# A change to a kernel

A Trainium2 kernel in raw Bass. Each change is traced through the code before it is run; then its result is given, and at the end why.

## The inputs

From the reference program:

~~~python
kernel_name = 'mk_gnn_resnorm_d2_gnn_r8_408538'
_drawn_inputs = setup_inputs
def setup_inputs(seed: int=0):
    np.random.seed(seed)
    _w = jnp.asarray
    def _rec_inputs():
        import jax
        import jax.numpy as jnp
        _gk = jax.random.key(seed)
        x = -0.000202 + 1 * jax.random.normal(jax.random.fold_in(_gk, 1), (12500, 128), jnp.float32)
        src = jax.random.randint(jax.random.fold_in(_gk, 2), (200000,), 0, 12500, jnp.int32)
        dst = jnp.minimum((12500 * jax.random.uniform(jax.random.fold_in(_gk, 3), (200000,)) ** 2.0).astype(jnp.int32), 99999)
        _o = jnp.argsort(dst, stable=True)
        src = src[_o]
        dst = dst[_o]
        return (x, src, dst)
    x, src, dst = _rec_inputs()
    def _L0_gnn_setup():
        import jax, jax.numpy as jnp
        import numpy as np
        N_NODES = 6250
        N_EDGES = 100000
        D = 128
        L = 3
        key = jax.random.key(seed)
        ks = jax.random.split(key, 8)
        h = jax.random.normal(ks[0], (N_NODES, D), dtype=jnp.float32)
        src = jax.random.randint(ks[1], (N_EDGES,), 0, N_NODES, dtype=jnp.int32)
        dst = jax.random.randint(ks[2], (N_EDGES,), 0, N_NODES, dtype=jnp.int32)
        w_scale = 0.05
        W1 = jax.random.normal(ks[3], (L, D, D), dtype=jnp.float32) * w_scale
        b1 = jnp.zeros((L, D), dtype=jnp.float32)
        W2 = jax.random.normal(ks[4], (L, D, D), dtype=jnp.float32) * w_scale
        b2 = jnp.zeros((L, D), dtype=jnp.float32)
        eps = jnp.zeros((L,), dtype=jnp.float32)
        return {'h': h, 'src': src, 'dst': dst, 'W1': W1, 'b1': b1, 'W2': W2, 'b2': b2, 'eps': eps}
    _L0_gnn_all = _L0_gnn_setup()
    _L0_gnn_in = {k: v for k, v in _L0_gnn_all.items() if k in ('W1', 'b1', 'W2', 'b2', 'eps')}
    del _L0_gnn_all
    def _L1_gnn_setup():
        import jax, jax.numpy as jnp
        import numpy as np
        N_NODES = 2500
        N_EDGES = 80000
        CHANNEL = 128
        LEAKY_ALPHA = 0.2
        key = jax.random.key(seed)
        k_h, k_w, k_a, k_s, k_d = jax.random.split(key, 5)
        C = CHANNEL
        h = jax.random.normal(k_h, (N_NODES, C), dtype=jnp.float32)
        w = jax.random.normal(k_w, (2 * C, C), dtype=jnp.float32) * np.sqrt(2.0 / (3 * C))
        a = jax.random.normal(k_a, (C, 1), dtype=jnp.float32) * np.sqrt(2.0 / (C + 1))
        src = jax.random.randint(k_s, (N_EDGES,), 0, N_NODES, dtype=jnp.int32)
        dst = jax.random.randint(k_d, (N_EDGES,), 0, N_NODES, dtype=jnp.int32)
        return {'h': h, 'w': w, 'a': a, 'src': src, 'dst': dst}
    _L1_gnn_all = _L1_gnn_setup()
    _L1_gnn_in = {k: v for k, v in _L1_gnn_all.items() if k in ('w', 'a')}
    del _L1_gnn_all
    return {'x': x, 'src': src, 'dst': dst, 'L0_gnn_W1': _L0_gnn_in['W1'], 'L0_gnn_b1': _L0_gnn_in['b1'], 'L0_gnn_W2': _L0_gnn_in['W2'], 'L0_gnn_b2': _L0_gnn_in['b2'], 'L0_gnn_eps': _L0_gnn_in['eps'], 'L1_gnn_w': _L1_gnn_in['w'], 'L1_gnn_a': _L1_gnn_in['a']}
def setup_inputs(seed=0):
    import zlib
    import numpy as np
    out = dict(_drawn_inputs(seed))
    spreads = {'L0_gnn_b1': (0.0, 0.1), 'L0_gnn_b2': (0.0, 0.1), 'L0_gnn_eps': (0.0, 2.0)}
    factors = {'L1_gnn_w': 4.339, 'L1_gnn_a': 4.181}
    for name, (base, spread) in spreads.items():
        noise = np.random.default_rng([zlib.crc32(name.encode()), seed]).standard_normal(out[name].shape)
        drawn = base * np.exp(spread * noise) if base else spread * noise
        out[name] = jnp.asarray(drawn.astype(out[name].dtype))
    for name, factor in factors.items():
        out[name] = (out[name] * factor).astype(out[name].dtype)
    return out
~~~

## The kernel

This version passes the check below. Parts that the changes do not touch are left out, as marked.

~~~python
from contextlib import ExitStack
import numpy as np
import concourse.bass as bass
from concourse import mybir
from concourse.alu_op_type import AluOpType as ALU
f32 = mybir.dt.float32
bf16 = mybir.dt.bfloat16
i32 = mybir.dt.int32
i16 = mybir.dt.int16
ACT = mybir.ActivationFunctionType
AX = mybir.AxisListType.X
PE_E, DVE_E, SP_E = mybir.EngineType.PE, mybir.EngineType.DVE, mybir.EngineType.SP
P = 128
D = 128
N = 12500
E = 200000
LAYERS = 3
C = 4
W = C * P
CHUNKS = -(-N // P)
# ... lines 21 to 25 left out
WINS = CHUNKS
ROWS = -(-E // P)
TPI = 16
HALF = TPI // 2
T = -(-(ROWS + WINS - 1) // TPI) * TPI
TURNS = T // TPI
GROUPS = T // HALF
RG = -(-T // P)
QROWS = RG * P
QPAD = QROWS * P
QUAD = 4
QUADS = TPI // QUAD
PAIRS = TPI // 2
BANKS = 4
PW = D + 1
ROW = PW + D
NEG_SLOPE = 0.2
LN_EPS = 1e-5
EP = 125
EC = E // EP
PP, PC = 112, 116
HI = CHUNKS
# ... lines 48 to 65 left out
KINDS = WINS + 1
# ... lines 67 to 69 left out
assert EP * EC == E and QROWS >= T and PP * PC == QPAD - E
assert QROWS == T and LAPS * LAP == T
assert T2 * P >= E and T2 <= QROWS and T2 % TPI == 0 and TAIL == RING and TPI == IN_HAND * QUAD
FIRST_A = LAYERS * T2
FIRST_B = FIRST_A + T
E_FULL = E // (P * P)
E_MORE = (E - E_FULL * P * P) // P
E_REST = E - (E_FULL * P + E_MORE) * P
assert E_FULL == RG - 1
class Count:
    def __init__(self, eng, sem):
        self.eng, self.sem, self.base, self.k, self.outer = eng, sem, 0, 0, []
    def add(self, ins):
        ins.then_inc(self.sem, 1)
        self.k += 1
    def wait(self):
        self.eng.wait_ge(self.sem, self.base + self.k)
# ... lines 87 to 93 left out
def gnn(nc, x, src, dst, w1, b1, w2, b2, eps, w, a, out):
    ctx = ExitStack()
    with ctx:
        def sb(name, shape, dt):
            return ctx.enter_context(nc.sbuf_tensor(name, shape, dt))
        def sem(name):
            return ctx.enter_context(nc.semaphore(name))
# ... lines 101 to 103 left out
        edge_src = nc.dram_tensor("edge_src", (QROWS, P), i32).ap()
        edge_dst = nc.dram_tensor("edge_dst", (QROWS, P), i32).ap()
# ... lines 106 to 108 left out
        rel_rows = nc.dram_tensor("rel_rows", (QROWS, P), i16).ap()
        lo_rows = nc.dram_tensor("lo_rows", (QROWS, P), i16).ap()
# ... lines 111 to 114 left out
        x1_of = nc.dram_tensor("x1_of", (QROWS, P, D), f32).ap()
        agg = sb("agg", [P, CHUNKS * D], f32)
        big = sb("big", [P, CHUNKS * PW], f32)
        q_rows = big[:, :]
        def per_tile(at, dt=f32):
            return big[:, at:at + QROWS].bitcast(dt).rearrange("p (r e) -> p r e", r=RG)
        def per_tile16(at):
            return big[:, at:at + QROWS // 2].bitcast(i16).rearrange("p (r e) -> p r e", r=RG)
        g_dst = per_tile(0, i32)
        g_rel = per_tile(QROWS)
        g_rel16 = per_tile16(2 * QROWS)
        g_src = per_tile(5 * QROWS // 2, i32)
        g_srcf = per_tile(7 * QROWS // 2)
        g_lo = per_tile(9 * QROWS // 2, i32)
        g_lo16 = per_tile16(11 * QROWS // 2)
        assert 6 * QROWS <= CHUNKS * PW
        given_src = big[0:EP, 0:EC].bitcast(i32)
        given_dst = big[0:EP, EC:2 * EC + 1].bitcast(i32)
        given_bi = big[0:EP, 2 * EC + 1:3 * EC + 2].bitcast(i32)
        given_b = big[0:EP, 3 * EC + 2:4 * EC + 3]
        given_down = big[0:EP, 4 * EC + 3:5 * EC + 3]
        pad_at = 5 * EC + 3
        pad_src = big[0:PP, pad_at:pad_at + PC].bitcast(i32)
        pad_dst = big[0:PP, pad_at + PC:pad_at + 2 * PC].bitcast(i32)
        iota_i = big[:, pad_at + 2 * PC:pad_at + 2 * PC + 2 * P].bitcast(i32)
        e_at = pad_at + 2 * PC + 2 * P
        e_srcf = big[:, e_at:e_at + QROWS].rearrange("p (r e) -> p r e", r=RG)
        e_rel = big[:, e_at + QROWS:e_at + 2 * QROWS].rearrange("p (r e) -> p r e", r=RG)
        assert e_at + 2 * QROWS <= CHUNKS * PW
        hi_t = big[:, 0:T]
        lo_row = big[:, T:T + HALF * P].bitcast(i16).rearrange("p (s e) -> p s e", s=2)
        lo_hot = big[:, T + HALF * P:T + 2 * HALF * P].bitcast(bf16).rearrange("p (s e) -> p s e", s=2)
        misc = T + 2 * HALF * P
        chosen = big[:, misc:misc + HALF * HI].rearrange("p (j h) -> p j h", j=HALF)
        rden = big[:, misc + HALF * HI:misc + (HALF + 1) * HI]
        rden_at = misc + (HALF + 1) * HI
        rden_3 = big[:, rden_at:rden_at + 3 * HI // 2].bitcast(bf16).rearrange("p (k h) -> p k h", k=3)
        turn_at = rden_at + 3 * HI // 2
        rden_ones = big[:, turn_at:turn_at + 2 * TPI].rearrange("p (s k t) -> p s k t", s=2, k=2)
        scalars = big[:, turn_at + 2 * TPI:turn_at + 6 * TPI].rearrange("p (s k b t) -> p s k b t", s=2, k=2, b=2)
        away_at = turn_at + 6 * TPI
        away = big[:, away_at:away_at + 2 * P].rearrange("p (k n) -> p k n", k=2)
        rest_at = away_at + 2 * P
        rden_rest = big[:, rest_at:rest_at + HI]
        rden_rows = big[0:HI, rest_at + HI:rest_at + HI + P]
        assert rest_at + HI + P <= CHUNKS * PW
        src_t = sb("src_t", [P, T], i32)
        exp_rel = sb("exp_rel", [P, 4, TPI + T], f32)
        exp_t = exp_rel[:, 0, :]
        exp_neg = exp_rel[:, 1, :]
        rel_t = exp_rel[:, 2, TPI:TPI + T]
        rel_neg_t = exp_rel[:, 3, TPI:TPI + T]
        exp_rel_4 = exp_rel[:, :, :].rearrange("p (k b) t -> p k b t", k=2)
# ... lines 168 to 173 left out
        tile_win = hot_mem[0:1, QUAD * ROW:QUAD * ROW + QROWS].bitcast(i32)
        assert QUAD * ROW + QROWS <= 2 * T2
        span_at = 6 * QROWS
        span_away = [big[:, span_at + k * QUAD * 2 * P:span_at + (k + 1) * QUAD * 2 * P].rearrange("p (t n) -> p t n", t=QUAD)
                     for k in range(2)]
        assert span_at + 2 * QUAD * 2 * P <= CHUNKS * PW
        e_src = rows[:, 0:QROWS].bitcast(i32).rearrange("p (r e) -> p r e", r=RG)
        e_dst = rows[:, QROWS:2 * QROWS].bitcast(i32).rearrange("p (r e) -> p r e", r=RG)
        e_win = exp_rel[:, 2, 0:QROWS].rearrange("p (r e) -> p r e", r=RG)
        e_first = exp_rel[:, 3, 0:QROWS].rearrange("p (r e) -> p r e", r=RG)
        row_src_t = exp_rel[:, 0, 0:T2].bitcast(i32)
        row_rel_t = exp_rel[:, 1, 0:T2]
        mix = [exp_rel[:, 0, k * P:k * P + KINDS] for k in range(8)]
        mix_1 = [exp_rel[:, 1, k:k + 1] for k in range(12)]
        mix_idx = exp_rel[:, 1, 12:13].bitcast(i32)
        mix_now = exp_rel[:, 1, 14:16].bitcast(i32)
# ... lines 190 to 199 left out
        hot_t = work[:, 0:QUADS * W].rearrange("p (q e) -> p q e", q=QUADS)
# ... lines 201 to 226 left out
        mixed_rows = sb("mixed_rows", [P, 1], f32)
# ... lines 228 to 239 left out
        ones = piece(P)
        before = piece(P)
# ... lines 242 to 245 left out
        first_i = piece(WINS).bitcast(i32)
        first_f = piece(WINS)
        window_f = piece(WINS)
        place = piece(WINS)
        edge_hot = piece(WINS)
        edge_rank = piece(WINS)
        start = piece(WINS)
        last_i = piece(RG).bitcast(i32)
        last_f = piece(RG)
        below = piece(RG * WINS).rearrange("p (r b) -> p r b", r=RG)
        begun = piece(RG * (WINS - 1)).rearrange("p (r b) -> p r b", r=RG)
# ... lines 257 to 277 left out
        eps1 = sb("eps1", [P, LAYERS], f32)
# ... lines 279 to 287 left out
        ps = [psum[:, i, :] for i in range(8)]
        den_ps = ps[4][:, 0:HI]
        iota_ps = ps[7][:, 0:P]
        a_ps = ps[6][:, 0:PW]
        exp_ps = ps[5][:, 0:TPI]
        const_in = sem("const_in")
        zeroed = sem("zeroed")
        nodes_in = sem("nodes_in")
# ... lines 296 to 301 stand in the diff
        rel_out = sem("rel_out")
        lo_out = sem("lo_out")
        consts = sem("consts")
        ones_set = sem("ones_set")
        down_ready = sem("down_ready")
        down_summed = sem("down_summed")
        order_known = sem("order_known")
        starts_ready = sem("starts_ready")
# ... lines 310 to 315 left out
        counted = sem("counted")
        summed_b = sem("summed_b")
# ... lines 318 to 329 left out
        g_ready = sem("g_ready")
        g_flipped = sem("g_flipped")
        g_taken = sem("g_taken")
# ... lines 333 to 364 left out
        kept = sems("kept", QUADS)
# ... lines 366 to 407 left out
        def load_windows(first, engine, n=HALF, of=tile_win):
            _, values = nc.values_load_multi_w_load_instructions(
                of[0:1, ds(first, n)], engines=(engine,), min_val=0, max_val=WINS - 1,
# ... lines 411 to 440 left out
        def flip(eng, bank, rows_in, n):
            for c in range(n):
                ins = eng.transpose(bank[:, c * P:(c + 1) * P], rows_in(c), ident[:, :])
            return ins
        block = ctx.enter_context(nc.Block())
        @block.sync
        def _(sp):
            flat = "q e -> (q e)"
            sp.wait_ge(consts, PADS)
            for given, ours in ((dst, e_dst), (src, e_src)):
                n = E_FULL * P * P
                sp.dma_start(ours[:, 0:E_FULL, :], given[0:n].rearrange("(r p e) -> p r e", p=P, e=P)).then_inc(e_in, 16)
# ... lines 453 to 470 stand in the diff
                with sp.Fori(0, T2) as t:
                    sp.wait_ge(mix_moved, 32 * (t + 1))
                    for n, ours in enumerate((mixed_src, mixed_dst)):
                        sp.dma_start(ours[ds(t, 1), :].rearrange("o e -> e o"), mix_now[:, n:n + 1],
                                     allow_slow_non_contiguous=True).then_inc(mix_kept, 16)
                sp.wait_ge(mix_kept, 32 * T2)
                for mixed, ours in ((mixed_dst, e_dst), (mixed_src, e_src)):
# ... lines 478 to 483 stand in the diff
                sp.wait_ge(info_taken, 1)
                sp.dma_start(row_info, info_t[0:2 * RG, :]).then_inc(info_out, 16)
                sp.wait_ge(info_out, 16)
                sp.dma_start(row_wins.rearrange("o (k t) -> o k t", k=2),
                             row_info.rearrange("(o k r) p -> o k (r p)", o=1, k=2)[:, :, 0:T2]).then_inc(wins_in, 16)
            def stage(of, lane, group):
                sp.dma_start(idx_now[:, lane * HALF:(lane + 1) * HALF], of[:, ds(group * HALF, HALF)]).then_inc(staged[lane], 16)
# ... lines 491 to 510 left out
            def keep_quad(lap, q):
# ... lines 512 to 514 left out
                sp.dma_start(x1_of[ds(lap * LAP + q * QUAD, QUAD), :, :].rearrange("r e d -> e r d"),
                             wide_quads[at][:, :, PW:ROW]).then_inc(kept[q % QUADS], 16)
            def release(lap, q):
                sp.wait_ge(kept[q % QUADS], 16 * (lap * (LAP // TPI) + q // QUADS + 2))
# ... lines 519 to 528 left out
            def stage_and_keep():
                for k in range(QUADS):
# ... lines 531 to 533 left out
                    keep_lap(i, True)
                keep_lap(LAPS - 1, False)
            def store_g(stage_no, b):
                s = b % G_BUFS
                sp.wait_ge(g_rows_done, stage_no * BLOCKS + b + 1)
                sp.dma_start(table_block(table_g, b), g_rows[:, s, 0:n_chunks(b), :]).then_inc(table_out[s], 16)
            def load_x(b):
                for p, c, rows_of_x in x_rows(x, b):
                    sp.dma_start(x_in[p, b % 3, c, :], rows_of_x).then_inc(x_loaded[b % 3], 16)
            sp.wait_ge(g_taken, QUADS)
            stage_first()
            send_row_info()
            sp.wait_ge(info_taken, 2)
            sp.dma_start(tile_info, info_t[0:RG, :]).then_inc(info_out, 16)
            stage_ahead(0)
            for b in range(BLOCKS):
                store_g(0, b)
            sp.wait_ge(g_ready, 4)
            sp.dma_start(rel_rows.rearrange("(r p) e -> p r e", p=P), g_rel16).then_inc(rel_out, 16)
            sp.wait_ge(g_ready, 5)
            sp.dma_start(lo_rows.rearrange("(r p) e -> p r e", p=P), g_lo16).then_inc(lo_out, 16)
            stage_ahead(1)
# ... lines 556 to 572 left out
            for k in range(QUADS):
# ... lines 574 to 578 left out
            for q in range(QUADS):
# ... lines 580 to 582 left out
            with sp.Fori(0, TURNS - 1) as i:
                for q in range(QUADS):
# ... lines 585 to 594 left out
        def _(pool):
# ... lines 596 to 603 left out
            own.add(pool.iota(first_i[:, :], [[P, WINS]], base=0, channel_multiplier=0))
            own.add(pool.memset(pad_src, 0))
            own.add(pool.memset(pad_dst, NPAD))
            own.add(pool.memset(given_dst[:, EC:EC + 1], NPAD))
            pool.wait_ge(consts, PADS + 1)
            pool.wait_ge(ones_set, 1)
            own.add(pool.affine_select(out=before, in_=ones[:, :], compare_op=ALU.is_gt, fill=0.0,
                                       base=0, pattern=[[1, P]], channel_multiplier=-1))
# ... lines 612 to 620 stand in the diff
                    for n, table in enumerate((edge_src, edge_dst)):
                        pool.indirect_dma_start(out=table.rearrange("q (e o) -> (q e) o", o=1),
                                                out_offset=bass.IndirectOffsetOnAxis(ap=edge_place_i[0:EP, 0:1], axis=0),
                                                in_=edge_now[0:EP, n:n + 1], in_offset=None).then_inc(edge_moved, 16)
                    pool.wait_ge(edge_moved, 32 * (t + 1))
                pool.sem_inc(regrouped, 1)
                with pool.Fori(0, T2) as t:
                    pool.wait_ge(edge_placed, EC + t + 1)
                    stand_alone(pool)
                    for n, table in enumerate((edge_src, edge_dst)):
                        pool.indirect_dma_start(out=mix_now[:, n:n + 1], out_offset=None,
                                                in_=table.rearrange("q (e o) -> (q e) o", o=1),
                                                in_offset=bass.IndirectOffsetOnAxis(ap=mix_idx, axis=0)).then_inc(mix_moved, 16)
                    pool.wait_ge(mix_moved, 32 * (t + 1))
            def gather_edges(table, to, landed):
                for r in range(RG):
                    pool.indirect_dma_start(out=to[:, r, :], out_offset=None, in_=table,
                                            in_offset=bass.IndirectOffsetOnAxis(ap=row_i[:, r:r + 1], axis=0)) \
                        .then_inc(landed, 16)
            def gather(lane, j, table, wide):
# ... lines 641 to 643 left out
                pool.indirect_dma_start(out=to, out_offset=None, in_=table,
                                        in_offset=bass.IndirectOffsetOnAxis(ap=idx_now[:, at:at + 1], axis=0)) \
# ... lines 646 to 654 left out
                        stand_alone(pool)
                    gather(lane, j, table, wide)
            def gather_rows(no, table, wide):
                with pool.Fori(0, LAPS if no == LAYER_A else LAPS2) as i:
                    for lane in range(AHEAD):
                        gather_lane(no, i, lane, table, wide)
                if no != LAYER_A:
# ... lines 662 to 667 stand in the diff
            for l in range(1, LAYERS):
                for s in range(G_BUFS):
                    pool.wait_ge(table_out[s], 16 * l * len(range(s, BLOCKS, G_BUFS)))
                gather_rows(l, table_g, D)
            for k in range(BLOCKS + 1):
                if k < BLOCKS:
                    s = k % 3
# ... lines 675 to 688 left out
            def weigh_half(turn, h):
                pool.wait_ge(weight_ready, 2 * turn + h + 1)
                for j in HOT_POOL:
# ... lines 692 to 694 left out
                    pool.tensor_scalar(hot[:, j, :], iota_f[:, :], scalars[:, h, 1, 0, j:j + 1], scalars[:, h, 0, 0, j:j + 1],
                                       ALU.is_equal, ALU.mult).then_inc(hot_pool, 1)
            def fetch_half(group, h):
                pool.wait_ge(idx_ready, group + 1)
                stand_alone(pool)
                for k, j in enumerate(FETCHED):
                    pool.indirect_dma_start(out=rden_ones[:, h, 0, j:j + 1], out_offset=None, in_=table_r,
                                            in_offset=bass.IndirectOffsetOnAxis(ap=idx_now[:, h * FETCHES + k:h * FETCHES + k + 1], axis=0)) \
# ... lines 703 to 713 left out
        def _(act):
            act.wait_ge(zeroed, 1)
            act.dma_start(eps1[:, 0:LAYERS], eps.rearrange("(o l) -> o l", o=1).to_broadcast([P, LAYERS])).then_inc(const_in, 16)
            act.dma_start(a_row, a.rearrange("c o -> o c").to_broadcast([P, D])).then_inc(const_in, 16)
            act.dma_start(w_pq[:, :].rearrange("p (h c) -> p h c", h=2)[:, :, 0:D],
                          w.rearrange("(h f) c -> f h c", h=2)).then_inc(const_in, 16)
# ... lines 720 to 735 left out
            act.wait_ge(ones_set, 2)
            for b in range(BLOCKS):
                act.wait_ge(x_flipped, b + 1)
                act.activation(agg_block(b), ps[X_BANKS[b % len(X_BANKS)]][:, 0:n_chunks(b) * P], ACT.Copy,
                               scale=eps1[:, 0:1]).then_inc(agg_scaled, 1)
# ... lines 741 to 744 left out
            for l in range(LAYERS - 1):
                act.activation(w21[:, l, :], ps[6][:, l * D:(l + 1) * D], ACT.Copy)
                act.activation(agg_bias[:, l:l + 1], ps[6][:, 2 * D + l:2 * D + l + 1], ACT.Identity,
                               bias=b1_next[:, l:l + 1], scale=eps1[:, l + 1:l + 2])
# ... lines 749 to 755 left out
            def begin_next(stage_no, b):
                act.wait_ge(next_done, stage_no * BLOCKS + b + 1)
                act.activation(agg_block(b), ps[6 + b % 2][:, 0:n_chunks(b) * P], ACT.Identity,
                               bias=agg_bias[:, stage_no:stage_no + 1],
                               scale=eps1[:, stage_no + 1:stage_no + 2]).then_inc(agg_set, 1)
# ... lines 761 to 763 left out
            def one_hots(l):
                def distances(turn, q):
                    quad = turn * IN_HAND + q
                    act.wait_ge(hot_ready, 2 + l * QUADS2 + quad - 1)
                    for j in range(QUAD):
                        t = q * QUAD + j
                        ins = act.activation(span_away[q % 2][:, j, :], iota_w[:, :], ACT.Abs, bias=rel_now[:, t:t + 1])
                    ins.then_inc(span_ready, 1)
# ... lines 772 to 789 left out
            act.wait_ge(g_taken, 2 * QUADS)
# ... lines 791 to 831 left out
            def score_turn(i, last):
                exponentials(i)
                for j in range(PAIRS):
                    if not last and j % (PAIRS // 2) == 1:
                        h = j // (PAIRS // 2)
                        act.wait_ge(hot_t_ready, i * QUADS + 2 * h + 2)
                        load_rel(h, i + 1)
                    if j % 2 == 0:
                        act.wait_ge(score_ready, i * QUADS + j // 2 + 1)
# ... lines 841 to 895 left out
            for k in range(BLOCKS + 1):
                if k < BLOCKS:
                    deviation(BLOCKS + k, k % 3, n_chunks(k))
                if k >= 1:
# ... lines 900 to 904 left out
                    for c in range(n_chunks(b)):
                        ins = act.activation(norm[:, s, c, :], agg_chunk(b * C + c), ACT.Identity,
                                             bias=shift[:, s, c:c + 1], scale=rstd[:, s, c:c + 1])
                    ins.then_inc(out_ready, 1)
        @block.tensor
        def _(pe):
            pe.sem_inc(rows_used, USED)
            pe.sem_inc(den_added, 8)
            pe.wait_ge(ones_set, 1)
            pe.wait_ge(consts, CONSTS)
            pe.wait_ge(down_ready, 1)
            pe.matmul(ps[1][:, 0:1], ones[0:EP, :], steps_down[0:EP, :], start=True, stop=False)
            pe.matmul(ps[1][:, 0:1], ones, mixed_rows[:, :], start=False, stop=True).then_inc(down_summed, 1)
            pe.wait_ge(order_known, 1)
            with pe.If(pe.value_load(unordered[0:1, 0:1], min_val=0, max_val=2 * E) > 0):
                pe.wait_ge(starts_ready, 1)
                pe.matmul(ps[0][0:EP, 0:WINS], ones[0:EP, 0:EP], place[0:EP, :], start=True, stop=True).then_inc(starts_summed, 1)
                with pe.Fori(0, EC) as t:
                    pe.wait_ge(edge_hot_ready, t + 1)
                    pe.matmul(ps[1][0:EP, 0:WINS], before[0:EP, 0:EP], edge_hot[0:EP, :], start=True, stop=True)
                    pe.matmul(ps[2][0:EP, 0:WINS], ones[0:EP, 0:EP], edge_hot[0:EP, :], start=True, stop=True) \
                        .then_inc(edge_ranked, 1)
                pe.wait_ge(starts_ready, 2)
                pe.matmul(ps[3][:, 0:WINS], ones[0:1, :], place[0:1, :], start=True, stop=True).then_inc(starts_summed, 1)
            def flip_edges(no, of):
                for q in range(QUADS):
                    m = no * QUADS + q
                    if m >= BANKS:
                        pe.wait_ge(g_taken, m - BANKS + 1)
                    for r in range(4 * q, min(4 * q + 4, RG)):
                        ins = pe.transpose(ps[m % BANKS][:, (r - 4 * q) * P:(r - 4 * q + 1) * P], of[:, r, :], ident[:, :])
                    ins.then_inc(g_flipped, 1)
            pe.wait_ge(g_ready, 1)
# ... lines 938 to 950 stand in the diff
                pe.transpose(ps[5][:, l * P:(l + 1) * P], w2_first[:, l, :], ident[:, :]).then_inc(w2_flipped, 1)
            pe.wait_ge(b2_ready, 1)
            for l in range(LAYERS - 1):
                pe.wait_ge(w2_taken, l + 1)
                pe.matmul(ps[6][:, l * D:(l + 1) * D], w2_flat[:, l, :], w1_next[:, l, :], start=True, stop=True)
# ... lines 956 to 966 stand in the diff
            pe.wait_ge(info_taken, 2)
            pe.wait_ge(w21_taken, LAYERS - 1)
            def row_of(t, wide):
                return slots[:, t, 0:wide]
            def sum_rows(no):
                with pe.Fori(0, RINGS2) as i:
                    for t in range(RING):
# ... lines 974 to 980 left out
                        ins = pe.matmul(sums_at(q, t % QUAD), ring[:, t, :], span_hot[q][:, t % QUAD, :], start=True, stop=True)
                        if t % QUAD == QUAD - 1:
                            ins.then_inc(rows_used, QUAD)
                pe.wait_ge(added[HALF - 1], (no + 1) * QUADS2 + IN_HAND)
            def down(stage_no, b, bank, weight):
                pe.wait_ge(hid_done, stage_no * BLOCKS + b + 1)
                for c in range(n_chunks(b)):
                    ins = pe.matmul(bank[:, c * D:(c + 1) * D], agg_chunk(b * C + c), weight, start=True, stop=True)
                ins.then_inc(down_done, 1)
# ... lines 990 to 1010 left out
            pe.wait_ge(g_ready, 3)
            flip_edges(2, g_srcf)
            pe.wait_ge(g_ready, 4)
            flip_edges(3, g_rel)
            pe.wait_ge(g_taken, 4 * QUADS)
# ... lines 1016 to 1021 left out
            for k in range(BLOCKS + 2):
# ... lines 1023 to 1033 left out
                if k >= 2:
# ... lines 1035 to 1040 left out
                    for c in range(n):
                        ins = pe.matmul(ps[4 + c][:, 0:2 * PW], x1_t[:, b % 2, c * P:(c + 1) * P], w_pq[:, :], start=True, stop=True)
                    ins.then_inc(pq_done, 1)
            pe.wait_ge(p_taken, BLOCKS)
            pe.wait_ge(q_taken, BLOCKS)
            def add_den(i, q):
                pe.wait_ge(den_hot_ready, i * QUADS + q + 1)
                for t in range(q * QUAD, (q + 1) * QUAD):
                    ins = pe.matmul(den_ps, den_hot[:, t % 8, 1, :], den_hot[:, t % 8, 0, 0:HI], start=False, stop=False)
                ins.then_inc(den_added, QUAD)
            pe.wait_ge(info_in, 16)
            pe.matmul(den_ps, zeros[:, :], zeros[:, 0:HI], start=True, stop=False)
            def score_turn(lap, u):
                turn = lap * (RING // TPI) + u
                for h in range(2):
                    windows = load_windows(turn * TPI + h * HALF, PE_E)
                    for j in range(h * PAIRS // 2, (h + 1) * PAIRS // 2):
                        pe.wait_ge(pos_ready, turn * PAIRS + j + 1)
                        if j % 2 == 0:
                            pe.wait_ge(hot_t_ready, turn * QUADS + j // 2 + 1)
                        for k in range(2):
# ... lines 1062 to 1067 left out
                            ins = pe.matmul(sums, ident[:, :], wide_quads[(u * TPI + t) // QUAD][:, t % QUAD, 0:PW],
                                            start=False, stop=True)
                        ins.then_inc(rows_used, 2)
# ... lines 1071 to 1075 left out
            for q in range(QUADS):
                add_den(TURNS, q)
            pe.matmul(den_ps, zeros[:, :], zeros[:, 0:HI], start=False, stop=True).then_inc(den_added, 1)
            def look_up(s, group):
                pe.wait_ge(lo_hot_ready, group + 1)
                for j in LOOKED:
                    to = ps[4 + 2 * s + j // QUAD][:, (j % QUAD) * HI:(j % QUAD + 1) * HI]
                    for k in range(3):
                        ins = pe.matmul(to, lo_hot[:, s, j * P:(j + 1) * P], rden_3[:, k, :], start=(k == 0), stop=(k == 2))
                ins.then_inc(looked_up, 1)
# ... lines 1086 to 1113 left out
        def _(dve):
# ... lines 1115 to 1128 left out
            dve.memset(ones[:, :], 1.0).then_inc(ones_set, 1)
# ... lines 1130 to 1133 left out
            own.add(dve.tensor_copy(first_f[:, :], first_i[:, :]))
            own.wait()
            own.add(dve.tensor_scalar(window_f[:, :], first_f[:, :], 1.0 / P, None, ALU.mult))
            def by_row(col):
                return col[:, :].rearrange("p (r o) -> p r o", o=1).to_broadcast([P, RG, P])
            def row_windows():
                own.add(dve.tensor_single_scalar(e_first.bitcast(i32), e_dst, P.bit_length() - 1, ALU.logical_shift_right))
                own.wait()
                own.add(dve.tensor_copy(e_win, e_first.bitcast(i32)))
                own.wait()
                for col, e in ((win_first, 0), (win_last, P - 1)):
                    own.add(dve.tensor_scalar(col[:, :].rearrange("p (r o) -> p r o", o=1), e_win[:, :, e:e + 1],
                                              float(WINS - 1), None, ALU.min))
                own.wait()
                own.add(dve.tensor_tensor(e_first, e_win, by_row(win_first), ALU.is_equal))
                own.wait()
            dve.wait_ge(e_in, 96)
# ... lines 1151 to 1168 stand in the diff
            dve.tensor_copy(unordered[:, :], ps[1][0:1, 0:1]).then_inc(order_known, 1)
# ... lines 1170 to 1175 stand in the diff
                    own.wait()
                dve.sem_inc(starts_ready, 1)
                dve.wait_ge(starts_summed, 1)
                own.add(dve.tensor_copy(place[0:EP, :], ps[0][0:EP, 0:WINS]))
                own.wait()
                with dve.Fori(0, EC) as t:
                    own.enter(t, 6)
                    own.wait()
                    dve.tensor_scalar(edge_hot[0:EP, :], window_f[0:EP, :], given_b[:, ds(t, 1)], None, ALU.is_equal) \
                        .then_inc(edge_hot_ready, 1)
                    own.add(dve.tensor_copy(edge_now[0:EP, 0:1], given_src[:, ds(t, 1)]))
                    own.add(dve.tensor_copy(edge_now[0:EP, 1:2], given_dst[:, ds(t, 1)]))
                    dve.wait_ge(edge_ranked, t + 1)
                    own.add(dve.tensor_tensor(edge_rank[0:EP, :], ps[1][0:EP, 0:WINS], place[0:EP, :], ALU.add))
                    own.wait()
                    own.add(dve.tensor_tensor(place[0:EP, :], ps[2][0:EP, 0:WINS], place[0:EP, :], ALU.add))
                    own.add(dve.tensor_tensor(edge_rank[0:EP, :], edge_rank[0:EP, :], edge_hot[0:EP, :], ALU.mult))
                    own.wait()
                    own.add(dve.reduce_sum(edge_place[0:EP, :], edge_rank[0:EP, :], axis=AX))
                    own.wait()
                    dve.tensor_copy(edge_place_i[0:EP, :], edge_place[0:EP, :]).then_inc(edge_placed, 1)
                    dve.wait_ge(edge_moved, 32 * (t + 1))
                    own.leave(EC)
# ... lines 1199 to 1203 left out
                def then(ins):
                    own.add(ins)
                    own.wait()
                then(dve.memset(begin, 0.0))
                then(dve.tensor_copy(begin[:, 1:WINS], ps[3][:, 0:WINS - 1]))
                then(dve.memset(begin[:, WINS:KINDS], float(E)))
                then(dve.memset(left, float(T2 * P - E)))
                then(dve.tensor_tensor(left[:, 0:WINS], ps[3][:, 0:WINS], begin[:, 0:WINS], ALU.subtract))
                then(dve.tensor_scalar(down, iota_w[:, 0:KINDS], -1.0, float(KINDS), ALU.mult, ALU.add))
                def choose(of, worth, chosen):
                    then(dve.scalar_tensor_tensor(mark, of, worth, down, ALU.is_equal, ALU.mult))
                    then(dve.tensor_reduce(top, mark, axis=AX, op=ALU.max))
                    then(dve.tensor_scalar(chosen, mark, top, None, ALU.is_equal))
                def place_of(chosen, to):
                    then(dve.tensor_tensor(product, chosen, begin, ALU.mult))
                    then(dve.tensor_reduce(to, product, axis=AX, op=ALU.add))
                def spend(chosen, amount, negative):
                    then(dve.scalar_tensor_tensor(left, chosen, negative, left, ALU.mult, ALU.add))
                    then(dve.scalar_tensor_tensor(begin, chosen, amount, begin, ALU.mult, ALU.add))
                with dve.Fori(0, T2) as t:
                    own.enter(t, 27)
                    then(dve.tensor_scalar(key, left, 0.0, float(1 << 22), ALU.is_equal, ALU.mult))
                    then(dve.tensor_tensor(key, key, left, ALU.add))
                    then(dve.tensor_reduce(least, key, axis=AX, op=ALU.min))
                    choose(key, least, low)
                    then(dve.tensor_scalar(minus, least, float(P), -1.0, ALU.min, ALU.mult))
                    then(dve.tensor_scalar(take, minus, -1.0, None, ALU.mult))
                    place_of(low, at_low)
                    spend(low, take, minus)
                    then(dve.tensor_reduce(most, left, axis=AX, op=ALU.max))
# ... lines 1234 to 1236 left out
                    then(dve.tensor_scalar(minus, rest, -1.0, None, ALU.mult))
                    spend(high, rest, minus)
                    then(dve.tensor_tensor(is_low, node_c[:, :], take, ALU.is_lt))
                    then(dve.tensor_tensor(shift_1, at_high, take, ALU.subtract))
                    then(dve.tensor_tensor(shift_2, at_low, shift_1, ALU.subtract))
                    then(dve.scalar_tensor_tensor(place_1, is_low, shift_2, shift_1, ALU.mult, ALU.add))
# ... lines 1243 to 1251 left out
            def take_edges(no, to, n):
                for q in range(QUADS):
                    m = no * QUADS + q
                    wide = min(4 * P, n - 4 * P * q)
                    dve.wait_ge(g_flipped, m + 1)
                    dve.tensor_copy(to[:, 4 * P * q:4 * P * q + wide], ps[m % BANKS][:, 0:wide]).then_inc(g_taken, 1)
            dve.tensor_copy(e_srcf, e_src).then_inc(g_ready, 1)
            own.add(dve.tensor_copy(e_rel, e_dst))
            dve.tensor_copy(info[:, 0:RG], win_first[:, :])
            dve.tensor_copy(info[:, RG:2 * RG], win_last[:, :]).then_inc(info_ready, 1)
            own.add(dve.tensor_scalar(off_last[:, :], win_last[:, :], float(P), -float(P), ALU.mult, ALU.add))
            own.wait()
            own.add(dve.scalar_tensor_tensor(off_first[:, :], win_first[:, :], float(P), off_last[:, :], ALU.mult, ALU.subtract))
            own.wait()
            own.add(dve.tensor_tensor(e_rel, e_rel, by_row(off_last), ALU.subtract))
            own.add(dve.tensor_tensor(e_first, e_first, by_row(off_first), ALU.mult))
            take_edges(0, row_src_t, T2)
            own.wait()
            dve.tensor_tensor(e_rel, e_rel, e_first, ALU.subtract).then_inc(g_ready, 1)
# ... lines 1271 to 1276 stand in the diff
                own.wait()
            dve.tensor_scalar(a_08[:, 0:D], a_row, 1.0 - NEG_SLOPE, None, ALU.mult)
            dve.memset(a_08[:, D:PW], 1.0)
            dve.wait_ge(weights_in, 16 * WEIGHTS)
# ... lines 1281 to 1292 stand in the diff
            own.add(dve.tensor_tensor(begun[:, :, :], start[:, 1:WINS].rearrange("p (o b) -> p o b", o=1).to_broadcast([P, RG, WINS - 1]),
                                      tile_c.rearrange("p (r o) -> p r o", o=1).to_broadcast([P, RG, WINS - 1]), ALU.is_le))
            own.wait()
            own.add(dve.tensor_reduce(tile_w[:, :], begun[:, :, :], axis=AX, op=ALU.add))
            own.wait()
            own.add(dve.tensor_tensor(row_f[:, :], tile_c[:, :], tile_w[:, :], ALU.subtract))
            own.wait()
            own.add(dve.tensor_copy(row_i[:, :], row_f[:, :]))
            own.wait()
            dve.sem_inc(pairs_ready, 1)
            dve.tensor_scalar(tile_wv[:, :], tile_w[:, :], float(P), None, ALU.mult)
# ... lines 1304 to 1339 left out
            def tile_edges():
                dve.wait_ge(src_in, 16 * RG)
                dve.tensor_copy(g_srcf, g_src).then_inc(g_ready, 1)
                take_edges(2, src_t, QROWS)
# ... lines 1344 to 1346 left out
                dve.tensor_copy(g_rel16, g_rel).then_inc(g_ready, 1)
                take_edges(3, rel_t, QROWS)
                own.add(dve.tensor_single_scalar(g_lo, g_src, P - 1, ALU.bitwise_and))
                own.wait()
                dve.tensor_copy(g_lo16, g_lo).then_inc(g_ready, 1)
# ... lines 1352 to 1368 left out
            def moments(ready, value, of, k, n):
                dve.wait_ge(ready, value)
                for c in range(n):
                    ins = dve.bn_stats(stats[:, k % 2, c, :], of(c))
                own.add(ins)
                own.wait()
                for c in range(n):
                    ins = dve.bn_aggr(mean_var[:, k % 3, c, :], stats[:, k % 2, c, :])
                ins.then_inc(var_ready, 1)
# ... lines 1378 to 1385 left out
            for k in range(BLOCKS + 2):
                if k < BLOCKS:
# ... lines 1388 to 1397 left out
                    for c in range(n):
                        ins = dve.tensor_scalar(p_rows[:, k % 3, c, PW:ROW], y[:, s, c, :], mean_var[:, k % 3, c, 0:1],
                                                rstd[:, k % 3, c:c + 1], ALU.subtract, ALU.mult)
                    ins.then_inc(x1_done, 1)
# ... lines 1402 to 1412 left out
            def den_quad(i, q):
# ... lines 1414 to 1419 left out
                dve.tensor_tensor(den_hot[:, at, 0, 0:HI], den_hot[:, at, 0, 0:HI], wide(exp_ps[:, here], HI),
                                  ALU.mult).then_inc(den_hot_ready, 1)
            def scores(i, k):
# ... lines 1423 to 1425 left out
                own.add(dve.tensor_tensor(of, of, a_ps.rearrange("p (o d) -> p o d", o=1).to_broadcast([P, QUAD, PW]), ALU.mult))
                own.wait()
                dve.tensor_reduce(score[:, k * QUAD:(k + 1) * QUAD], of, axis=AX, op=ALU.add).then_inc(score_ready, 1)
            def mask_scores(i):
                dve.wait_ge(score_ready, 2 + i * QUADS)
                own.add(dve.tensor_tensor(score[:, :], score[:, :], inside[:, :], ALU.mult))
# ... lines 1432 to 1439 left out
            def score_turn(i, last):
# ... lines 1441 to 1443 left out
                for k in range(QUADS):
# ... lines 1445 to 1449 left out
                    if k == QUADS // 2:
                        dve.tensor_single_scalar(hilo_i[:, 0, :], src_t[:, ds(i * TPI, TPI)], 7, ALU.logical_shift_right)
# ... lines 1452 to 1457 left out
                        own.add(dve.scalar_tensor_tensor(inside[:, :], rel_turn[:, :], float(P), inside[:, :], ALU.is_lt, ALU.mult))
                        own.wait()
                        own.add(dve.tensor_scalar(outside[:, :], inside[:, :], 1e30, -1e30, ALU.mult, ALU.add))
                    if k >= QUADS // 2 and not last:
                        hot_pairs(i + 1, k - QUADS // 2)
# ... lines 1463 to 1476 left out
            for q in range(QUADS):
                den_quad(TURNS, q)
            dve.wait_ge(rows_used, USED + FIRST_B)
            own.add(dve.tensor_single_scalar(hi_t.bitcast(i32), src_t[:, :], 7, ALU.logical_shift_right))
# ... lines 1481 to 1501 left out
            own.add(dve.tensor_scalar(rel_neg_t, rel_t, -1.0, None, ALU.mult))
# ... lines 1503 to 1511 left out
            def weights_of(s, group, lap, added_next=None):
                dve.wait_ge(looked_up, group + 1)
                for j in LOOKED:
                    of = ps[4 + 2 * s + j // QUAD][:, (j % QUAD) * HI:(j % QUAD + 1) * HI]
                    ins = dve.scalar_tensor_tensor(chosen[:, j, :], iota_f[:, 0:HI], hi_t[:, ds(group * HALF + j, 1)], of,
                                                   ALU.is_equal, ALU.mult, accum_out=rden_ones[:, s, 0, j:j + 1])
                own.add(ins)
                given = exp_rel_4[:, :, :, ds(TPI + group * HALF, HALF)]
                dve.lower_ap(given)
# ... lines 1521 to 1526 left out
                dve.tensor_tensor(scalars[:, s, :, :, :],
                                  rden_ones[:, s, :, :].rearrange("p k (o t) -> p k o t", o=1).to_broadcast([P, 2, 2, HALF]),
                                  given, ALU.mult).then_inc(weight_ready, 1)
# ... lines 1530 to 1555 left out
            for k in range(BLOCKS + 1):
# ... lines 1557 to 1560 left out
                if k >= 1:
# ... lines 1562 to 1564 left out
                    dve.scalar_tensor_tensor(shift[:, s, 0:n], mean_var[:, s, 0:n, 0], -1.0, rstd[:, s, 0:n],
                                             ALU.mult, ALU.mult).then_inc(shift_ready, 1)
_INS = ["x", "src", "dst", "L0_gnn_W1", "L0_gnn_b1", "L0_gnn_W2", "L0_gnn_b2", "L0_gnn_eps", "L1_gnn_w", "L1_gnn_a"]
def kernel(**inputs):
# ... lines 1569 to 1572 left out
    for name in _INS:
        given = np.ascontiguousarray(inputs[name])
        arrays[f"in_{name}"] = given
        args.append(nc.dram_tensor(f"in_{name}", given.shape, mybir.dt.from_np(given.dtype), kind="ExternalInput").ap())
# ... lines 1577 to 1579 left out
~~~

## The check

Each version is built for the chip and then run in the instruction-level simulator with its race detector on. The run must end, and the outputs must be finite and agree with the reference within bounds. A version can fail by a data race, a semaphore race, a deadlock, NaN or inf, wrong values, a read of memory that it has not written, or a refusal by the build. The simulator fills memory that was never written with NaN and refuses most reads of bytes that still belong to an earlier tile. The race detector takes semaphore waits and drains, with what follows from them, as order. Queue order serves between TensorE's matmuls and transposes, except in the row-tile case below; on another engine it does not order a compute instruction's write after an earlier compute instruction's read, whatever the distance. It also counts as data races, when nothing orders them, two engines on one PSUM bank and 32-partition quadrant, reads included; two matmuls from different row tiles of one tiling mode into one bank and quadrant; and two Pool instructions in which different Q7 cores both read or both write the same 16 partitions, the cores being counted from each operand's start partition. A wait on an engine's compute instruction covers its earlier compute instructions. Most reads of SBUF or PSUM bytes last written under another tensor's name are refused, padding included.

## Change 1, to the kernel above

~~~diff
--- before.py
+++ after.py
@@ -296,6 +296,7 @@
         weights_in = sem("weights_in")
         edges_in = sem("edges_in")
         given_in = sem("given_in")
+        src_given = sem("src_given")
         last_in = sem("last_in")
         info_out = sem("info_out")
         info_in = sem("info_in")
@@ -453,18 +454,17 @@
                 sp.dma_start(ours[0:E_MORE, E_FULL, :], given[n:n + E_MORE * P].rearrange("(p e) -> p e", e=P)).then_inc(e_in, 16)
                 sp.dma_start(ours[E_MORE:E_MORE + 1, E_FULL, 0:E_REST],
                              given[n + E_MORE * P:E].rearrange("(p e) -> p e", p=1)).then_inc(e_in, 16)
-            for given, ours in ((src, edge_src), (dst, edge_dst)):
-                sp.dma_start(ours.rearrange(flat)[0:E].rearrange("(p e) -> p e", p=EP),
-                             given.rearrange("(p e) -> p e", p=EP)).then_inc(edges_in, 16)
-            sp.dma_start(given_src, src.rearrange("(p e) -> p e", p=EP)).then_inc(given_in, 16)
             sp.dma_start(given_dst[:, 0:EC], dst.rearrange("(p e) -> p e", p=EP)).then_inc(given_in, 16)
             sp.wait_ge(consts, CONSTS)
             sp.dma_start(given_dst[0:EP - 1, EC:EC + 1], dst[EC:E].rearrange("(p e) -> p e", e=EC)[:, 0:1],
                          allow_slow_non_contiguous=True).then_inc(given_in, 16)
+            for given, ours in ((src, edge_src), (dst, edge_dst)):
+                sp.dma_start(ours.rearrange(flat)[0:E].rearrange("(p e) -> p e", p=EP),
+                             given.rearrange("(p e) -> p e", p=EP)).then_inc(edges_in, 16)
             for ours, pad in ((edge_src, pad_src), (edge_dst, pad_dst)):
                 sp.dma_start(ours.rearrange(flat)[E:QPAD].rearrange("(p e) -> p e", p=PP),
                              pad).then_inc(edges_in, 16)
-            sp.wait_ge(edges_in, 64)
+            sp.dma_start(given_src, src.rearrange("(p e) -> p e", p=EP)).then_inc(src_given, 16)
             sp.wait_ge(order_known, 1)
             with sp.If(sp.value_load(unordered[0:1, 0:1], min_val=0, max_val=2 * E) > 0):
                 sp.wait_ge(regrouped, 1)
@@ -478,6 +478,7 @@
                     n = E_FULL * P
                     sp.dma_start(ours[:, 0:E_FULL, :], mixed[0:n, :].rearrange("(r p) e -> p r e", p=P)).then_inc(e_in, 16)
                     sp.dma_start(ours[0:T2 - n, E_FULL, :], mixed[n:T2, :]).then_inc(e_in, 16)
+            sp.wait_ge(edges_in, 64)
             sp.dma_start(last_i[:, :], edge_dst[:, P - 1:P].rearrange("(r p) o -> p (r o)", p=P),
                          allow_slow_non_contiguous=True).then_inc(last_in, 16)
             def send_row_info():
@@ -612,9 +613,9 @@
             own.add(pool.affine_select(out=ident[:, :], in_=ident[:, :], compare_op=ALU.not_equal, fill=1.0,
                                        base=0, pattern=[[-1, P]], channel_multiplier=1))
             assert own.k == CONSTS
-            pool.wait_ge(edges_in, 64)
             pool.wait_ge(order_known, 1)
             with pool.If(pool.value_load(unordered[0:1, 0:1], min_val=0, max_val=2 * E) > 0):
+                pool.wait_ge(edges_in, 64)
                 with pool.Fori(0, EC) as t:
                     pool.wait_ge(edge_placed, t + 1)
                     stand_alone(pool)
@@ -662,6 +663,7 @@
                     for lane in range(TAIL_LANES):
                         gather_lane(no, LAPS2, lane, table, wide)
             gather_rows(0, x, D)
+            pool.wait_ge(edges_in, 64)
             pool.wait_ge(pairs_ready, 1)
             gather_edges(edge_src, g_src, src_in)
             gather_edges(edge_dst, g_dst, dst_in)
@@ -938,13 +940,18 @@
             flip_edges(0, e_srcf)
             pe.wait_ge(info_ready, 1)
             pe.transpose(ps[4][:, 0:P], info, ident[:, :]).then_inc(info_flipped, 1)
+            pe.wait_ge(g_ready, 2)
+            flip_edges(1, e_rel)
+            pe.wait_ge(counted, 1)
+            pe.wait_ge(g_taken, 2 * QUADS)
+            for r in range(RG):
+                ins = pe.matmul(ps[0][:, 0:WINS], ones[:, :], below[:, r, :], start=(r == 0), stop=(r == RG - 1))
+            ins.then_inc(summed_b, 1)
             pe.wait_ge(nodes_in, 16 * (X_PARTS + 1))
             for b in range(BLOCKS):
                 if b >= len(X_BANKS):
                     pe.wait_ge(agg_scaled, b - len(X_BANKS) + 1)
                 flip(pe, ps[X_BANKS[b % len(X_BANKS)]], lambda c: agg_chunk(b * C + c), n_chunks(b)).then_inc(x_flipped, 1)
-            pe.wait_ge(g_ready, 2)
-            flip_edges(1, e_rel)
             pe.wait_ge(agg_scaled, BLOCKS)
             pe.wait_ge(weights_in, 16 * WEIGHTS)
             for l in range(LAYERS - 1):
@@ -956,11 +963,6 @@
                 pe.matmul(ps[6][:, 2 * D + l:2 * D + l + 1], w1_next[:, l, :], b2_col[:, l:l + 1], start=True, stop=True)
                 pe.matmul(ps[7][:, l * D:(l + 1) * D], b2_wide[:, l, :], w1_next[:, l, :], start=True,
                           stop=True).then_inc(w21_done, 1)
-            pe.wait_ge(counted, 1)
-            pe.wait_ge(g_taken, 2 * QUADS)
-            for r in range(RG):
-                ins = pe.matmul(ps[0][:, 0:WINS], ones[:, :], below[:, r, :], start=(r == 0), stop=(r == RG - 1))
-            ins.then_inc(summed_b, 1)
             pe.wait_ge(info_ready, 2)
             pe.wait_ge(info_taken, 1)
             pe.transpose(ps[4][:, 0:P], info, ident[:, :]).then_inc(info_flipped, 1)
@@ -1151,18 +1153,12 @@
             row_windows()
             own.add(dve.tensor_tensor(e_rel, e_win, by_row(win_last), ALU.is_lt))
             own.wait()
-            own.add(dve.tensor_tensor(e_rel, e_rel, e_first, ALU.is_gt))
-            own.wait()
-            own.add(dve.tensor_reduce(mixed_rows[:, :], big[:, e_at + QROWS:e_at + 2 * QROWS], axis=AX, op=ALU.add))
-            own.wait()
-            dve.wait_ge(const_in, 48)
-            dve.tensor_scalar(eps1[:, :], eps1[:, :], 1.0, None, ALU.add).then_inc(ones_set, 1)
-            dve.wait_ge(given_in, 48)
-            own.add(dve.tensor_single_scalar(given_bi, given_dst, P.bit_length() - 1, ALU.logical_shift_right))
-            own.wait()
-            own.add(dve.tensor_copy(given_b, given_bi))
-            own.wait()
-            own.add(dve.tensor_tensor(given_down, given_b[:, 1:EC + 1], given_b[:, 0:EC], ALU.is_lt))
+            flat_rel, flat_first = big[:, e_at + QROWS:e_at + 2 * QROWS], exp_rel[:, 3, 0:QROWS]
+            own.add(dve.scalar_tensor_tensor(flat_rel, flat_rel, 1.0, flat_first, ALU.mult, ALU.is_gt,
+                                             accum_out=mixed_rows[:, :]))
+            own.wait()
+            dve.wait_ge(given_in, 32)
+            own.add(dve.tensor_tensor(given_down, given_dst[:, 1:EC + 1], given_dst[:, 0:EC], ALU.is_lt))
             own.wait()
             dve.reduce_sum(steps_down[0:EP, :], given_down, axis=AX).then_inc(down_ready, 1)
             dve.wait_ge(down_summed, 1)
@@ -1170,6 +1166,11 @@
             dve.wait_ge(order_known, 1)
             with dve.If(dve.value_load(unordered[0:1, 0:1], min_val=0, max_val=2 * E) > 0):
                 own_before = (own.base, own.k)
+                dve.wait_ge(src_given, 16)
+                own.add(dve.tensor_single_scalar(given_bi, given_dst, P.bit_length() - 1, ALU.logical_shift_right))
+                own.wait()
+                own.add(dve.tensor_copy(given_b, given_bi))
+                own.wait()
                 for b in range(WINS):
                     own.add(dve.tensor_scalar(given_down, given_b[:, 0:EC], float(b), 0.0, ALU.is_lt, ALU.add,
                                               accum_out=place[0:EP, b:b + 1]))
@@ -1271,6 +1272,14 @@
             dve.wait_ge(info_flipped, 1)
             dve.tensor_copy(info_t, ps[4][:, 0:P]).then_inc(info_taken, 1)
             take_edges(1, row_rel_t, T2)
+            dve.wait_ge(const_in, 48)
+            dve.tensor_scalar(eps1[:, :], eps1[:, :], 1.0, None, ALU.add).then_inc(ones_set, 1)
+            dve.wait_ge(last_in, 16)
+            own.add(dve.tensor_copy(last_f[:, :], last_i[:, :]))
+            own.wait()
+            for r in range(RG):
+                ins = dve.tensor_scalar(below[:, r, :], first_f[:, :], last_f[:, r:r + 1], None, ALU.is_gt)
+            ins.then_inc(counted, 1)
             for h in range(2):
                 own.add(dve.tensor_tensor_reduce(out=junk, in0=w_pq[:, h * PW:h * PW + D], in1=a_row, scale=NEG_SLOPE, scalar=0.0,
                                                  op0=ALU.mult, op1=ALU.add, accum_out=w_pq[:, h * PW + D:(h + 1) * PW]))
@@ -1281,12 +1290,6 @@
             for l in range(LAYERS - 1):
                 ins = dve.tensor_scalar(b2_wide[:, l, :], ones[:, :], b2_col[:, l:l + 1], None, ALU.mult)
             ins.then_inc(b2_ready, 1)
-            dve.wait_ge(last_in, 16)
-            own.add(dve.tensor_copy(last_f[:, :], last_i[:, :]))
-            own.wait()
-            for r in range(RG):
-                ins = dve.tensor_scalar(below[:, r, :], first_f[:, :], last_f[:, r:r + 1], None, ALU.is_gt)
-            ins.then_inc(counted, 1)
             dve.wait_ge(summed_b, 1)
             own.add(dve.tensor_tensor(start[:, :], ps[0][:, 0:WINS], window_f[:, :], ALU.add))
             own.wait()
~~~

### Trace

1. Hunks in order.
 - New semaphore `src_given`.
 - SP: `given_dst` and its extra column load first, then the four `edges_in` DMAs, then `given_src` (now on `src_given`). `wait_ge(edges_in, 64)` moves below the `If`.
 - Pool: its `edges_in` wait goes inside the `If`, and again after `gather_rows(0, x, D)`.
 - PE: `flip_edges(1, e_rel)` and the `below` matmuls (ps[0], `summed_b`) move ahead of the x flips.
 - DVE: `mixed_rows` comes from one `scalar_tensor_tensor`; `given_in` is awaited to 32; `given_down` compares `given_dst` directly; `given_bi`/`given_b` and the `src_given` wait go inside the `If`; the `eps1` increment and the `below` block move after `take_edges(1, ...)`.

2. Is the fused `mixed_rows` right? T = ceil((1563 + 98 - 1)/16)*16 = 1664, so RG = 13 and QROWS = 1664. `flat_rel` is the memory of `e_rel`, and `flat_first` that of `e_first`, both [128, 1664]. The result is (rel * 1.0) > first, in place over equal patterns, both values being 0 or 1. `weights_of` uses the same instruction with `ALU.mult` and `accum_out` as a one-hot lookup, which only works if the accumulator sums. The sum here is therefore the old `tensor_reduce`. `e_rel` is next written whole by `own.add(dve.tensor_copy(e_rel, e_dst))`. No difference.

3. Is `given_dst` complete at 32? Two DMAs raise `given_in`, the [0:EC] body and the one-column load, 16 each: 32 means both are done. EC = 1600, and column 1600 holds the next partition's first edge, with the `NPAD` memset in partition 124. The memset is ordered before the column DMA by `sp.wait_ge(consts, CONSTS)`. The int32 operands stay small, far below 2^24, so the fp32 ALU compares exactly (the Trainium skill's VectorE page gives that limit). Sorted `dst` gives zero steps down. Counting node steps rather than window steps can only send more inputs into the branch.

4. Is the branch taken with these inputs? `src = src[_o]; dst = dst[_o]` leaves `dst` sorted, so steps down are 0. Edges per node are fewest near the end: 200000/(2*12500) = 8 per node, about 1024 per 128-node window. A row of 128 edges therefore spans at most two windows, and `mixed_rows` is 0. `unordered` is 0, and the `If` bodies are skipped on SP, Pool, PE and DVE.

5. Are the edge tables complete before use? SP reads `edge_dst` for `last_i` after its own `edges_in` 64. Pool's scatter into the tables follows the wait inside the `If`; its gathers of `edge_src`/`edge_dst` follow the new wait after `gather_rows(0, x, D)`. Four DMAs of 16 make 64. The pads' SBUF sources come from Pool memsets ordered by `consts`. This closes for both paths.

6. Can the PE and DVE moves lock up? PE now waits `g_ready` 2, then for m = 4..7 `g_taken` 1..4, then `counted` 1 and `g_taken` 8, before any x flip. DVE reaches `take_edges(1)` after `info_flipped` 1, which PE issued just before. DVE then waits `const_in` 48 (ACT DMAs started after `zeroed`) and `last_in` 16 (SP, after `edges_in` 64). None needs `x_flipped`. ACT's `ones_set` 2 comes from the moved `eps1` line, before `counted`. No cycle appears in the printed lines.

7. Does ps[0] clash? The `below` matmuls follow `g_taken` 8, so every read of banks 0 to 3 is over. DVE reads ps[0] after `summed_b`. `X_BANKS` is in left-out lines; the old code flipped x with no wait for `take_edges(0)` on banks 0 to 3, which would have been a conflict there, so those banks are not in it. A later write of ps[0], `flip_edges(2, ...)`, comes after `g_ready` 3, which DVE raises in `tile_edges` after reading `start`'s source. Order holds.

8. Are the moved readers of `eps1`, `below` and `last_f` safe? `last_f` is awaited by `own.wait()`, and `counted` on the last `below` write covers the earlier ones. ACT scales only after `ones_set` 2. In the branch, `given_b` is formed before the loop over WINS, each step awaited. The count `own_before` is taken before the additions; its use at the end of the branch is left out.

9. Who waits for `given_src`? The load is `sp.dma_start(given_src, ...).then_inc(src_given, 16)`, outside any `If`. Because `src_given` is created by this diff, all its waits are in the diff: only `dve.wait_ge(src_given, 16)`, within the `If`. Before, `given_in` 48 on DVE covered it unconditionally. By step 4 the branch is skipped, so nothing awaits this DMA directly.

10. Do its bytes get reused? `given_src` is `big[0:125, 0:1600]`. `g_dst = per_tile(0, i32)` is `big[:, 0:1664]`, which contains it. Pool writes that through `gather_edges(edge_dst, g_dst, dst_in)` after `edges_in` 64 and `pairs_ready`. Later `hi_t` and the Q rows also write those columns.

11. Does another wait supply the order? `edges_in` counts DMAs issued earlier, and says nothing of this one. `pairs_ready` follows `start`, `summed_b`, `counted` and `last_in`; the `last_i` DMA was issued on SP after `given_src`. That proves that `given_src` was issued. The Trainium skill's DMA page says completion is not FIFO per issuing engine and that a later k = 1 DMA's semaphore says nothing about an earlier k = 16 DMA's other 15 engines. The remaining SP waits concern other semaphores. The chain has no wait on `src_given` between the landing of `given_src` and the write of `g_dst`.

12. Could it also produce wrong values? In time the load of 800 KB would very likely land long before the gather, after all the layer-0 rows, so the numbers would stay right. The detector counts order through waits and drains rather than elapsed time.

13. Weighing: steps 2 to 8 close. The one fault is the unawaited `given_src` DMA against the later gather into `g_dst` on the path where the branch is skipped. It is a write-write pair on `big[0:125, 0:1600]`, with no wait on `src_given` between. The forecast is a data race; the remaining chance of passing rests on the detector treating one queue's DMAs as completing in order.

Verdict before the run: it fails with a data race (chance of passing: 21 in 100).

### Result

The version failed with a semaphore race.

~~~text
SemaphoreRace: The program ends on core 0 but no engine of the core is ordered after these semaphore increments. Wait for each on core 0 before the program ends (a plain Pool drain also waits for Pool's own DMAs):
  semaphore $106 src_given: SP (I-66) (incremented it to 16)
~~~

## Trying a fix

Steps 9 to 11 found the fault. The message's semaphore $106, `src_given`, raised to 16 by SP's I-66, is the `given_src` load; its only wait stands in the skipped DVE branch. Pool needs that wait unconditionally, before it gathers into `g_dst`; there it also orders the overlapping write.

~~~diff
--- before.py
+++ after.py
@@ -665,4 +665,5 @@
             gather_rows(0, x, D)
             pool.wait_ge(edges_in, 64)
+            pool.wait_ge(src_given, 16)
             pool.wait_ge(pairs_ready, 1)
             gather_edges(edge_src, g_src, src_in)
~~~

Pool now takes the full count of `src_given` on both paths, so the increment is ordered before the program ends and the load lands before `g_dst` is written. SP issues this load before the `If` and it depends on no Pool gather, so no cycle arises; DVE's wait inside the branch remains valid. No count or space total changes. The remaining risk is a hidden second fault in the moved PE and DVE work, whose memory layout rests partly on left-out lines. Chance of passing: 86 in 100.

The patched version passed the check.

The run confirms that an unconditional wait on `src_given` clears the fault; the patched version was not run on a chip. Pool's wait cures it: the landing is now ordered before the program ends and before both gathers. The gather of `edge_src` into `g_src` also waits, although only `g_dst` covers `given_src`. The change stays whole. By the printed lines, an unconditional wait ahead of DVE's `If` would serve too, since `pairs_ready` carries DVE's order to Pool; that form was not run.

## Why change 1 failed

The deciding rule is in the message: some engine of the core must be ordered after each DMA's semaphore increment before the program ends. Only a wait on `src_given` would give that order here. A wait inside a runtime branch does not meet it when the branch is skipped and the DMA is issued outside. Before the change this load raised `given_in`, and the unconditional `dve.wait_ge(given_in, 48)` covered it.

On a chip: the Trainium skill's DMA page says that only a DMA's full increment shows its data landed. In the printed lines `g_dst` covers the same columns of `big`. The load has all of `gather_rows(0, x, D)` to finish, so damage is improbable. Not run.

The trace in hindsight. Step 9 was right that "nothing awaits this DMA directly". Step 13 went wrong in turning this into "a write-write pair on `big[0:125, 0:1600]`" as the one fault. It never asked what the checker does with an increment that no engine is ordered after. The check lists a semaphore race apart from a data race, and such an increment needs no second access to fail.

Step 11 found no wait on `src_given` ahead of the write of `g_dst` in the printed lines. The message agrees as far as it goes: DVE's wait for `last_in`, a later SP DMA, did not count as a wait for this one's increment. Why no data race was reported as well is not shown.

In the patched version Pool's own wait stands before the gather. The arithmetic of steps 2 to 4 recounts correctly.

To carry over. When a change moves the wait on a DMA into a runtime branch but leaves the DMA outside, follow the skipped path: a DMA's increment that no engine is ordered after before the program ends is itself a semaphore race, even if its bytes are never read.
